# A change to a kernel

A Trainium2 kernel in Tile for eight cores. Each change is traced through the code before it is run; then its result is given, and at the end why.

## The inputs

From the reference program:

~~~python
kernel_name = 'mk_flamingo_gated_d1_seqx_r4_655735'
~~~

The reference program's inputs, by name, type and shape, before any split over the cores:

~~~text
x: bfloat16 [8, 112, 512]
ctx_512: bfloat16 [8, 375, 128]
g_xattn: bfloat16 [1]
g_ffn: bfloat16 [1]
L0_xattn_Wq: bfloat16 [2048, 512]
L0_xattn_w_kc_q: bfloat16 [16, 128, 384]
L0_xattn_w_kc_kv: bfloat16 [16, 128, 128]
L0_xattn_W_qr: bfloat16 [16, 384, 64]
L0_xattn_W_kr: bfloat16 [16, 128, 64]
L0_xattn_Wo: bfloat16 [512, 2048]
L0_ffn_router_w: bfloat16 [512, 8]
L0_ffn_w1: bfloat16 [8, 512, 1024]
L0_ffn_w2: bfloat16 [8, 1024, 1024]
L0_ffn_w3: bfloat16 [8, 1024, 512]
~~~

## The kernel

This version passes the check below. Parts that the changes do not touch are left out, as marked.

~~~python
import numpy as np
import ml_dtypes
from contextlib import ExitStack
import concourse.bass as bass
import concourse.tile as tile
from concourse import mybir
from concourse.masks import make_identity
BF = mybir.dt.bfloat16
F32 = mybir.dt.float32
ALU = mybir.AluOpType
ACT = mybir.ActivationFunctionType
ALL8 = ("core_a", "core_b", "hbm")
GROUPS = [list(range(8))]
B, S, D = 8, 112, 512
L, DC, DQ, R = 375, 128, 384, 64
# ... lines 16 to 24 stand in the diff
TP = 64 + W
KP = DC + 2
GW = 136
def input_shard_spec():
    return {
        "x": (None, ALL8, None),
        "L0_xattn_Wq": (ALL8, None),
        "L0_xattn_w_kc_q": (ALL8, None, None),
        "L0_xattn_w_kc_kv": (ALL8, None, None),
        "L0_xattn_W_qr": (ALL8, None, None),
        "L0_xattn_W_kr": (ALL8, None, None),
        "L0_xattn_Wo": (None, ALL8),
        "L0_ffn_w1": (ALL8, None, None),
        "L0_ffn_w2": (ALL8, None, None),
        "L0_ffn_w3": (ALL8, None, None),
    }
def _rope(length, dim):
    inv = 1.0 / 10000.0 ** (np.arange(0, dim, 2, dtype=np.float32) / dim)
    f = np.arange(length, dtype=np.float32)[:, None] * inv[None, :]
    return np.repeat(np.sin(f), 2, axis=-1), np.repeat(np.cos(f), 2, axis=-1)
def _tables():
    parts, cols, at = [], {}, 0
    def add(name, a):
        nonlocal at
        full = np.zeros((128, a.shape[1]), np.float32)
        full[: a.shape[0]] = a
        parts.append(full)
        cols[name] = (at, a.shape[1])
        at += a.shape[1]
    sin, cos = _rope(L, DC)
    sg = np.concatenate([-sin[:, : DC // 2], sin[:, DC // 2 :]], axis=1)
    add("kcos", cos.reshape(LP, LT * DC))
    add("ksin", sg.reshape(LP, LT * DC))
    sin, cos = _rope(S, DQ)
    h = DQ // 2
    rot = np.concatenate([sin[:, h:], -sin[:, :h]], axis=1)
    add("qcos", cos.T.reshape(3, 128, S).transpose(1, 0, 2).reshape(128, 3 * S))
    add("qsin", rot.T.reshape(3, 128, S).transpose(1, 0, 2).reshape(128, 3 * S))
    live = np.array([p < W or p >= 64 for p in range(TP)], np.float32)
    add("rank", (np.triu(np.ones((TP, TP), np.float32), 1) - 128.0 * np.eye(TP, dtype=np.float32)) * live[:, None])
    add("slot", np.tile(np.arange(T, dtype=np.float32) - 128.0, (128, 1)))
    add("live", np.tile(live[:, None], (1, 128)))
    return np.concatenate(parts, axis=1).astype(ml_dtypes.bfloat16), cols
def kernel(tc: tile.TileContext, ins: dict, outs: list) -> None:
# ... lines 69 to 73 left out
    sync_dep = mybir.DependencyInfo(mybir.DependencyClass.Sync, mybir.DependencyReason.DATA)
    with ExitStack() as st:
        const = st.enter_context(tc.tile_pool(name="const", bufs=1))
        wpool = st.enter_context(tc.tile_pool(name="wts", bufs=1))
        act = st.enter_context(tc.tile_pool(name="act", bufs=1))
        work = st.enter_context(tc.tile_pool(name="work", bufs=3))
        small = st.enter_context(tc.tile_pool(name="small", bufs=8))
        psum = st.enter_context(tc.tile_pool(name="psum", bufs=1, space=bass.MemoryType.PSUM))
        st.enter_context(tc.manual_schedule())
        banks = {"sc": 2, "st": 3, "px": 3}
        def ps(tag, dtype=F32):
            return psum.tile([128, 512 if dtype == F32 else 1024], dtype, tag=tag, name="ps", bufs=banks[tag])
        xo = act.tile([T, D], BF, name="xo")
        nc.sync.dma_start(out=xo[:], in_=ins["x"][:, :, :].flatten().rearrange("(p f) -> p f", p=T))
        ident_t = const.tile([128, 128], BF, name="ident")
        make_identity(nc, ident_t[:])
        ident = ident_t[:]
        mhalf = const.tile([128, 1], F32, name="mhalf")
        nc.gpsimd.memset(mhalf[:], -0.5)
        ones = const.tile([128, 128], BF, name="ones")
        nc.gpsimd.memset(ones[:], 1.0)
        idr = wpool.tile([128, 4, GW], BF, name="idr")
        for k in range(4):
            nc.gpsimd.tensor_copy(idr[:, k, 0:128], ident)
        wq = wpool.tile([128, 2, D], BF, name="wq")
        tab = const.tile([128, tab_np.shape[1]], BF, name="tab")
        t_ = {k: tab[:, a : a + n] for k, (a, n) in cols.items()}
        kvn = act.tile([LP, B, LT * DC], BF, name="kvn", tag="F")
        ctx_v = ins["ctx_512"][:, :, :].rearrange("b (p t) d -> p b (t d)", t=LT)
        k0, q0 = 2 * LT * DC, 2 * LT * DC + 6 * S
        wqr = wpool.tile([128, 2, 3, R], BF, name="wqr")
        wkr = wpool.tile([128, 2, R], BF, name="wkr")
        wcq = wpool.tile([128, 2, DQ], BF, name="wcq")
        wckv = wpool.tile([128, 2, DC], BF, name="wckv")
        wo = wpool.tile([128, 4, 256], BF, name="wo")
        rw = wpool.tile([128, 4, 8], BF, name="rw")
        gx = const.tile([128, 2], BF, name="gx")
        nc.scalar.dma_start(out=wq[:], in_=ins["L0_xattn_Wq"][:, :].rearrange("(h k) d -> k h d", k=128))
        nc.sync.dma_start(out=wqr[:], in_=ins["L0_xattn_W_qr"][:, :, :].rearrange("h (t p) r -> p h t r", p=128))
        nc.scalar.dma_start(out=wkr[:], in_=ins["L0_xattn_W_kr"][:, :, :].rearrange("h d r -> d h r"))
        nc.sync.dma_start(out=tab[:, 0:k0], in_=tab_d[:, 0:k0])
        nc.scalar.dma_start(out=kvn[:, 0:4, :], in_=ctx_v[:, 0:4, :])
        nc.sync.dma_start(out=wcq[:], in_=ins["L0_xattn_w_kc_q"][:, :, :].rearrange("h k q -> k h q"))
        nc.scalar.dma_start(out=tab[:, k0:q0], in_=tab_d[:, k0:q0])
        warm = const.tile([128, 1], F32, name="warm")
        nc.scalar.activation(warm[:], mhalf[:], ACT.Exp)
        late = [
            (kvn[:, 4:8, :], ctx_v[:, 4:8, :]),
            (wo[:], ins["L0_xattn_Wo"][:, :].rearrange("(t p) k -> p t k", p=128)),
            (wckv[:], ins["L0_xattn_w_kc_kv"][:, :, :].rearrange("h k d -> k h d")),
            (rw[:], ins["L0_ffn_router_w"][:, :].rearrange("(t p) e -> p t e", p=128)),
            (gx[:, 0:1], ins["g_xattn"][:].unsqueeze(0).to_broadcast([128, 1])),
            (gx[:, 1:2], ins["g_ffn"][:].unsqueeze(0).to_broadcast([128, 1])),
            (tab[:, q0:], tab_d[:, q0:]),
        ]
        def stats_of(parts):
            n = parts[0].shape[0]
            stats = small.tile([n, len(parts), 6], F32, name="stats")
            for i, p in enumerate(parts):
                nc.vector.bn_stats(stats[:, i, :], p)
            mv = small.tile([n, 2], F32, name="mv")
            nc.vector.bn_aggr(mv[:], stats[:].rearrange("p a b -> p (a b)"))
            rs = small.tile([n, 1], F32, name="rs")
            nc.vector.tensor_scalar(rs[:], mv[:, 1:2], 1e-5, None, ALU.add)
            last = nc.gpsimd.tensor_tensor(rs[:], rs[:], mhalf[:n, :], ALU.pow)
            return mv, rs, last
        kv = act.tile([LP, B, LT, KP], BF, name="kv")
        kvt = act.tile([128, B, LT * LP], BF, name="kvt", tag="H")
        wqt = wpool.tile([128, 4, 256], BF, name="wqt")
        xnt = [act.tile([128, 4, W], BF, name=f"xnt{w}") for w in range(2)]
        xall = [act.tile([128, 8, 4 * W], BF, name=f"xall{w}", tag=f"X{w}") for w in range(2)]
        gm = []
        def fold_scores(h):
            pt = ps("sc", BF)
            for t in range(3):
                nc.tensor.transpose(pt[:R, t * 128 : (t + 1) * 128], wqr[:, h, t, :], ident)
            nc.tensor.transpose(pt[:R, 384:512], wkr[:, h, :], ident)
            wt = work.tile([R, 768 + 128], BF, name="wt", bufs=2)
            nc.scalar.copy(wt[:, 384:896], pt[:R, 0:512])
            nc.scalar.copy(wt[:, 0:384], pt[:R, 0:384])
            g = wpool.tile([128, 6 * 128], BF, name=f"g{h}")
            for half in range(2):
                pg = ps("sc")
# ... lines 157 to 162 left out
        def rope_keys(eng, b0, nb):
# ... lines 164 to 168 left out
            for b in range(nb):
                src = kvn[:, b0 + b, :].rearrange("p (t d) -> p t d", d=DC)
# ... lines 171 to 179 left out
        def transpose_keys(b, copy):
            pt = ps("sc", BF)
# ... lines 182 to 189 left out
        with tc.collective(replica_groups=GROUPS, shared_outs=[xall[0][:], xall[1][:]], sems=2) as cc:
            heat = ps("st")
# ... lines 192 to 195 left out
            mv1, rs1, _ = stats_of([xo[:]])
            nc.vector.tensor_scalar(xn[:], xo[:], mv1[:, 0:1], rs1[:], ALU.subtract, ALU.mult)
            for h in range(2):
                pq = ps("sc", BF)
# ... lines 200 to 202 left out
            pt = ps("px", BF)
            for k in range(4):
                nc.tensor.transpose(pt[:, k * T : (k + 1) * T], xn[:, k * 128 : (k + 1) * 128], ident[:T, :T])
            for w in range(2):
                src = pt[:, : 4 * T].rearrange("p (k c) -> p k c", k=4)[:, :, w * W : (w + 1) * W]
                nc.vector.tensor_copy(xnt[w][:], src)
                inc = cc.remote_dma_broadcast_einops(
                    xall[w][:], xnt[w][:].rearrange("p k c -> p (k c)"), remote_sem=cc.sems[w], repeat="R p f -> S p R f"
                )
                cc.wait_inc(cc.sems[w], inc, acquire=[xall[w][:]])
            rope_keys(nc.vector, 0, 2)
            sent = fold_scores(0)
            for dst, src in late:
                ld = nc.sync.dma_start(out=dst, in_=src)
                tc.add_manual_dep(ld.ins, sent.ins.name, sync_dep, reason="behind the gather of x")
# ... lines 218 to 220 left out
        tg = const.tile([128, 2], F32, name="tg")
        mm = []
        xot = act.tile([128, 4 * T], BF, name="xot")
        def fold_router():
            nc.scalar.activation(tg[:], gx[:], ACT.Tanh)
            pw = ps("px")
            for k in range(4):
                nc.tensor.matmul(pw[:, 0:8], lhsT=ones[:], rhs=rw[:, k, :], start=k == 0, stop=k == 3)
            rwm = small.tile([128, 8], F32, name="rwm")
            nc.scalar.activation(rwm[:], pw[:, 0:8], ACT.Copy, scale=1.0 / D)
            for k in range(4):
                nc.gpsimd.tensor_tensor(idr[:, k, 128:GW], rw[:, k, :], rwm[:], ALU.subtract)
        def fold_out(h):
            pt = ps("px", BF)
            for t in range(4):
                nc.tensor.transpose(pt[:, t * 128 : (t + 1) * 128], wo[:, t, h * 128 : (h + 1) * 128], ident)
            wot = work.tile([128, 512], BF, name="wot", bufs=2)
            nc.scalar.copy(wot[:], pt[:, :512])
            return wot
        def fold_out2(h, wot):
            pm = ps("px")
            nc.tensor.matmul(pm[:], lhsT=wckv[:, h, :], rhs=wot[:], start=True, stop=True)
            m = wpool.tile([128, D], BF, name=f"m{h}")
            nc.vector.tensor_scalar(m[:], pm[:], tg[:, 0:1], None, ALU.mult)
            mm.append(m)
        def flip_own():
            pt = ps("px", BF)
            for k in range(4):
                nc.tensor.transpose(pt[:, k * T : (k + 1) * T], xo[:, k * 128 : (k + 1) * 128], ident[:T, :T])
            nc.scalar.copy(xot[:], pt[:, : 4 * T])
        qa = act.tile([128, B, 2, S], BF, name="qa")
        qhs = {}
        def project(h, w):
            pq = ps("px")
            for k in range(4):
                nc.tensor.matmul(
                    pq[:, :448],
                    lhsT=wqt[:, k, h * 128 : (h + 1) * 128],
                    rhs=xall[w][:, :, k * W : (k + 1) * W],
                    start=k == 0,
                    stop=k == 3,
                )
            qh = work.tile([128, 448], BF, name="qh")
            qhs[h, w] = qh
            return nc.scalar.copy(qh[:], pq[:, :448])
        qrs = {}
        def rotate(h, w):
            qr = work.tile([128, 2, 3, 448], BF, name="qr", bufs=2)
            qrs[h, w] = qr
            for t in range(3):
                pb = ps("st")
                nc.tensor.matmul(pb[:, :448], lhsT=wcq[:, h, t * 128 : (t + 1) * 128], rhs=qhs[h, w][:], start=True, stop=True)
                qb = work.tile([128, 448], BF, name="qb")
                nc.scalar.copy(qb[:], pb[:, :448])
                for half, nm in enumerate(("qcos", "qsin")):
                    tb = t_[nm][:, t * S : (t + 1) * S].rearrange("p (r j) -> p r j", j=J)
                    nc.vector.tensor_tensor(
                        qr[:, half, t, :].rearrange("p (r b j) -> p r b j", b=4, j=J),
                        qb[:].rearrange("p (r b j) -> p r b j", b=4, j=J),
                        tb.unsqueeze(2).to_broadcast([128, 8, 4, J]),
                        ALU.mult,
                    )
        def absorb(h, w):
            qr = qrs[h, w]
            pa = ps("px")
# ... lines 286 to 290 left out
            nc.scalar.copy(
# ... lines 292 to 296 left out
        def row_max(b):
            mx = small.tile([S, 2], F32, name="mx")
            for h in range(2):
                pc = ps("sc")
                nc.tensor.matmul(pc[:S, :L], lhsT=qa[:, b, h, :], rhs=kvt[:, b, :], start=True, stop=True)
                nc.vector.tensor_reduce(mx[:, h : h + 1], pc[:S, :L], mybir.AxisListType.X, ALU.max, negate=True)
            mxs[b] = mx
        def diagonal(b):
            dg = work.tile([S, 2, S], BF, name="dg")
            for h in range(2):
                nc.scalar.activation(dg[:, h, :], ident[:S, :S], ACT.Copy, scale=mxs[b][:, h : h + 1])
            dgs[b] = dg
        def exponents(b):
            pr = work.tile([LP, 2, LT, S], BF, name="pr")
            for h in range(2):
                st_ = ps("st")
                for t in range(LT):
                    o = st_[:LP, t * S : (t + 1) * S]
                    nc.tensor.matmul(
                        o, lhsT=kvt[:, b, t * LP : (t + 1) * LP], rhs=qa[:, b, h, :], start=t == 0, stop=False, skip_group_check=True
                    )
                nc.tensor.matmul(
                    st_[:LP, : LT * S],
                    lhsT=ones[:S, :LP],
                    rhs=dgs[b][:, h, :].unsqueeze(1).to_broadcast([S, LT, S]),
                    start=False,
                    stop=True,
                    skip_group_check=True,
                )
                nc.scalar.activation(pr[:, h, :, :].rearrange("p t s -> p (t s)"), st_[:LP, : LT * S], ACT.Exp)
            pts[b] = pr
        def context(b):
            px = ps("px")
            for h in range(2):
                for t in range(LT):
                    nc.tensor.matmul(
                        px[:S, h * 256 : h * 256 + DC + 1],
                        lhsT=pts[b][:, h, t, :],
                        rhs=kv[:, b, t, 0 : DC + 1],
                        start=t == 0,
                        stop=t == LT - 1,
                    )
            two = px[:S, :].rearrange("p (h c) -> p h c", h=2)
            rec = small.tile([S, 2], F32, name="rec")
            nc.vector.reciprocal(rec[:].unsqueeze(2), two[:, :, DC : DC + 1])
            cn = work.tile([S, 2, DC], BF, name="cn")
            nc.vector.tensor_tensor(cn[:], two[:, :, 0:DC], rec[:].unsqueeze(2).to_broadcast([S, 2, DC]), ALU.mult)
            cns[b] = cn
        def flip_context(b):
            pt = ps("px", BF)
            for h in range(2):
                nc.tensor.transpose(pt[:, h * S : (h + 1) * S], cns[b][:, h, :], ident[:S, :S])
            view = lambda a: a.rearrange("p (h r j) -> p h r j", h=2, j=J)
            nc.scalar.copy(cx[:, b // 4, :, :, b % 4, :], view(pt[:, : 2 * S]))
        po = [act.tile([128, 8, 4, W], BF, name=f"po{w}", tag=f"P{w}") for w in range(2)]
        pi = [act.tile([128, 32 * W + 8], BF, name=f"pi{w}", tag=f"I{w}") for w in range(2)]
        nc.gpsimd.memset(pi[0][:, 32 * W :], 0.0)
        def project_out(w, cc):
            for c in range(4):
                pp = ps("st")
                for h in range(2):
                    nc.tensor.matmul(
                        pp[:, :448],
                        lhsT=mm[h][:, c * 128 : (c + 1) * 128],
                        rhs=cx[:, w, h, :, :, :].rearrange("p r b j -> p (r b j)"),
                        start=h == 0,
                        stop=h == 1,
                    )
                src = pp[:, :448].rearrange("p (r q) -> p r q", r=8)
                if c % 2:
                    nc.scalar.copy(po[w][:, :, c, :], src)
                else:
                    nc.vector.tensor_copy(po[w][:, :, c, :], src)
            inc = cc.remote_dma_broadcast_einops(
                pi[w][:, : 32 * W].rearrange("p (r f) -> p r f", r=8),
                po[w][:].rearrange("p r c q -> p r (c q)"),
                remote_sem=cc.sems[w],
# ... lines 374 to 620 stand in the diff
            for w in range(2):
                p = slice(64 * w, 64 * w + W)
                nc.vector.tensor_copy(fo[p, 0:HW], fin[0][p, :HW])
                nc.scalar.copy(fo[p, HW:D], fin[1][p, :HW])
                inc = cc.remote_dma_broadcast_einops(fa[p, :, :], fo[p, :], remote_sem=cc.sems[w], repeat="R p f -> S p R f")
                cc.wait_inc(cc.sems[w], inc, acquire=[fa[p, :, :]])
        for b in range(B):
            eng = nc.sync if b % 2 else nc.scalar
            p0 = 64 * (b // 4) + J * (b % 4)
            eng.dma_start(out=out[b, :, :].rearrange("(r j) f -> j r f", j=J), in_=fa[p0 : p0 + J, :, :])
~~~

## The check

Each version is built for the chip and then run in the instruction-level simulator with its race detector on. The run must end, and the outputs must be finite and agree with the reference within bounds. A version can fail by a data race, a semaphore race, a deadlock, NaN or inf, wrong values, a read of memory that it has not written, or a refusal by the build. The simulator fills memory that was never written with NaN and refuses most reads of bytes that still belong to an earlier tile. Tile gives a tile its slot at its first write; tiles of one tag take their slots in the order in which the code first writes them, while other ready work may be reordered; a deadlock over slots is found when the kernel is built. The race detector takes semaphore waits and drains, with what follows from them, as order. Queue order serves between TensorE's matmuls and transposes, except in the row-tile case below; on another engine it does not order a compute instruction's write after an earlier compute instruction's read, whatever the distance. It also counts as data races, when nothing orders them, two engines on one PSUM bank and 32-partition quadrant, reads included; two matmuls from different row tiles of one tiling mode into one bank and quadrant; and two Pool instructions in which different Q7 cores both read or both write the same 16 partitions, the cores being counted from each operand's start partition. A wait on an engine's compute instruction covers its earlier compute instructions. Most reads of SBUF or PSUM bytes last written under another tensor's name are refused, padding included.

## Change 1, to the kernel above

~~~diff
--- before.py
+++ after.py
@@ -16,9 +16,9 @@
 LP, LT = 125, 3
 J = S // 8
 T = B * J
-CAP = 80
-NT = CAP // 16
-OV = S - CAP
+C0, C1 = 32, 48
+N0, N1 = C0 // 16, C1 // 16
+OV = S - C0 - C1
 NO = OV // 16
 HW = D // 2
 W = T // 2
@@ -374,247 +374,328 @@
                 rearrange="R p S f -> S p R f",
             )
             cc.wait_inc(cc.sems[w], inc, acquire=[pi[w][:, : 32 * W]])
+        rows = [slice(0, 64), slice(64, TP)]
+        x2 = act.tile([TP, D], F32, name="x2")
+        xn2 = act.tile([TP, D], BF, name="xn2")
+        stats2 = const.tile([TP, 2, 6], F32, name="stats2")
+        mv2 = const.tile([TP, 2], F32, name="mv2")
+        rs2 = const.tile([TP, 1], F32, name="rs2")
+        nb2 = const.tile([TP, 1], F32, name="nb2")
+        lgs = const.tile([TP, 2, 8], F32, name="lgs")
+        lg = const.tile([TP, 8], F32, name="lg")
+        top = const.tile([TP, 8], F32, name="top")
+        mask = const.tile([TP, 8], BF, name="mask")
+        mask1 = const.tile([TP, 8], BF, name="mask1")
+        oh0 = act.tile([64, 8, C0], BF, name="oh0")
+        oh1 = act.tile([TP, 8, C1 + OV], BF, name="oh1")
+        def sum_own(w):
+            m = 64 if w == 0 else W
+            p = rows[w]
+            for i in range(2):
+                p2 = ps("px")
+                for c in range(2):
+                    o = p2[p, GW * c : GW * (c + 1)]
+                    f = 2 * i + c
+                    x0 = f * T + w * W
+                    nc.tensor.matmul(o, lhsT=xot[:, x0 : x0 + m], rhs=idr[:, f, :], start=True, stop=False)
+                    for r in range(8):
+                        x0 = (4 * r + f) * W
+                        nc.tensor.matmul(o, lhsT=pi[w][:, x0 : x0 + m], rhs=idr[:, f, :], start=False, stop=r == 7)
+                v = p2[p, : 2 * GW].rearrange("p (c g) -> p c g", c=2)
+                nc.vector.tensor_reduce(
+                    lgs[p, i, :], v[:, :, 128:].rearrange("p c g -> p g c"), mybir.AxisListType.X, ALU.add
+                )
+                nc.scalar.copy(x2[p, i * HW : (i + 1) * HW].rearrange("p (c g) -> p c g", c=2), v[:, :, :128])
+        def pick(w):
+            p = rows[w]
+            nc.vector.tensor_tensor(lg[p, :], lgs[p, 0, :], lgs[p, 1, :], ALU.add)
+            nc.vector.max(top[p, :], lg[p, :])
+            nc.vector.tensor_scalar(mask[p, :], lg[p, :], top[p, 3:4], None, ALU.is_ge)
+            if w:
+                nc.vector.tensor_scalar(mask1[p, :], lg[p, :], top[p, 3:4], None, ALU.is_ge)
+            for i in range(2):
+                nc.vector.bn_stats(stats2[p, i, :], x2[p, i * HW : (i + 1) * HW])
+            nc.vector.bn_aggr(mv2[p, :], stats2[p, :, :].rearrange("p a b -> p (a b)"))
+            nc.vector.tensor_scalar(rs2[p, :], mv2[p, 1:2], 1e-5, None, ALU.add)
+            nc.gpsimd.tensor_tensor(rs2[p, :], rs2[p, :], mhalf[p, :], ALU.pow)
+        def place(w):
+            p = rows[w]
+            q = slice(0, p.stop)
+            pk = ps("sc")
+            nc.tensor.matmul(pk[q, 0:8], lhsT=t_["rank"][q, q], rhs=(mask1 if w else mask)[q, :], start=True, stop=True)
+            pos = small.tile([TP, 8], F32, name="pos")
+            nc.vector.tensor_copy(pos[q, :], pk[q, 0:8])
+            nc.vector.tensor_scalar(nb2[p, :], mv2[p, 0:1], rs2[p, :], -1.0, ALU.mult, ALU.mult)
+            nc.scalar.activation(xn2[p, :], x2[p, :], ACT.Identity, bias=nb2[p, :], scale=rs2[p, :])
+            oh = oh1 if w else oh0
+            n = oh.shape[2]
+            for e in range(8):
+                nc.vector.tensor_scalar(oh[q, e, :], t_["slot"][q, 0:n], pos[q, e : e + 1], None, ALU.is_equal)
+            if w == 0:
+                nc.vector.scalar_tensor_tensor(
+                    mask1[q, :], pos[q, :], float(C0 - 128), mask[q, :], op0=ALU.is_ge, op1=ALU.mult
+                )
+        xs0 = act.tile([128, 8, 4, C0], BF, name="xs0")
+        xr0 = act.tile([128, 8, 4, C0], BF, name="xr0")
+        xs1 = [act.tile([128, 8, 2, C1], BF, name=f"xs1{c}") for c in range(2)]
+        xr1 = [act.tile([128, 8, 2, C1], BF, name=f"xr1{c}") for c in range(2)]
+        xso = act.tile([128, 8, 4 * OV + 2], BF, name="xso")
+        xro = act.tile([128, 8, 4 * OV + 2], BF, name="xro")
+        def send(cc, i, dst, src, **kw):
+            inc = cc.remote_dma_broadcast_einops(dst, src, remote_sem=cc.sems[i], **kw)
+            cc.wait_inc(cc.sems[i], inc, acquire=[dst])
+        flat4 = lambda a: a[:].rearrange("p e m c -> p e (m c)")
+        def dispatch0(cc, i):
+            for m in range(0, 4, 2):
+                pg = ps("px")
+                for j in range(2):
+                    nc.tensor.matmul(
+                        pg[:, j * 8 * C0 : (j + 1) * 8 * C0],
+                        lhsT=xn2[0:64, (m + j) * 128 : (m + j + 1) * 128],
+                        rhs=oh0[:].rearrange("p e c -> p (e c)"),
+                        start=True,
+                        stop=True,
+                    )
+                dst = xs0[:, :, m : m + 2, :].rearrange("p e m c -> p m e c")
+                src = pg[:, : 16 * C0].rearrange("p (m e c) -> p m e c", m=2, e=8)
+                (nc.vector.tensor_copy if m else nc.scalar.copy)(dst, src)
+            send(cc, i, flat4(xr0), flat4(xs0), rearrange="R p S f -> S p R f")
+        def dispatch1(cc, i):
+            for m in range(4):
+                pg = ps("px")
+                nc.tensor.matmul(
+                    pg[:, : 8 * C1], lhsT=xn2[:, m * 128 : (m + 1) * 128], rhs=oh1[:, :, 0:C1], start=True, stop=True
+                )
+                src = pg[:, : 8 * C1].rearrange("p (e c) -> p e c", e=8)
+                (nc.scalar.copy if m % 2 else nc.vector.tensor_copy)(xs1[m // 2][:, :, m % 2, :], src)
+                if m % 2:
+                    send(cc, i + m // 2, flat4(xr1[m // 2]), flat4(xs1[m // 2]), rearrange="R p S f -> S p R f")
+        def dispatch_rest(cc, i):
+            pn = ps("sc")
+            nc.tensor.matmul(pn[:, 0:8], lhsT=t_["live"][:TP, :], rhs=mask1[:], start=True, stop=True)
+            nc.vector.tensor_copy(xso[:, :, 4 * OV : 4 * OV + 2], pn[:, 0:8].unsqueeze(2).to_broadcast([128, 8, 2]))
+            for m in range(4):
+                pg = ps("px")
+                nc.tensor.matmul(
+                    pg[:, : 8 * OV], lhsT=xn2[:, m * 128 : (m + 1) * 128], rhs=oh1[:, :, C1:], start=True, stop=True
+                )
+                nc.vector.tensor_copy(
+                    xso[:, :, m * OV : (m + 1) * OV], pg[:, : 8 * OV].rearrange("p (e c) -> p e c", c=OV)
+                )
+            send(cc, i, xro[:], xso[:], rearrange="R p S f -> S p R f")
+        w1 = wpool.tile([128, 4, 1024], BF, name="w1")
+        w2 = wpool.tile([128, 8, 1024], BF, name="w2")
+        w3 = wpool.tile([128, 8, D], BF, name="w3")
+        def layer1(get, w, h1):
+            per = 512 // w
+            for m in range(0, 8, per):
+                pf = ps("st")
+                for j in range(per):
+                    for k in range(4):
+                        nc.tensor.matmul(
+                            pf[:, j * w : (j + 1) * w],
+                            lhsT=w1[:, k, (m + j) * 128 : (m + j + 1) * 128],
+                            rhs=get(k).rearrange("p r (t j) -> p t r j", j=16),
+                            start=k == 0,
+                            stop=k == 3,
+                        )
+                nc.scalar.activation(h1[:, m : m + per, :].rearrange("p m c -> p (m c)"), pf[:, : per * w], ACT.Silu)
+        def layer2(h1, w, h2, ms=range(8)):
+            for m in ms:
+                pf = ps("st")
+                for k in range(8):
+                    nc.tensor.matmul(
+                        pf[:, :w], lhsT=w2[:, k, m * 128 : (m + 1) * 128], rhs=h1[:, k, :], start=k == 0, stop=k == 7
+                    )
+                nc.scalar.activation(h2[:, m, :], pf[:, :w], ACT.Silu)
+        def layer3(h2, t, dst):
+            pf = ps("st")
+            for k in range(8):
+                nc.tensor.matmul(
+                    pf[:], lhsT=h2[:, k, t * 128 : (t + 1) * 128], rhs=w3[:, k, :], start=k == 0, stop=k == 7
+                )
+            nc.vector.tensor_copy(dst, pf[:])
+        ybo = act.tile([128, NO, D], BF, name="ybo")
+        nc.gpsimd.memset(ybo[:], 0.0)
         after = project(0, 0)
+        for w, nm in ((w1, "w1"), (w2, "w2"), (w3, "w3")):
+            ld = nc.sync.dma_start(out=w[:], in_=ins["L0_ffn_" + nm][0, :, :].rearrange("(t p) i -> p t i", p=128))
+            tc.add_manual_dep(ld.ins, after.ins.name, sync_dep, reason="behind the gather of x")
         project(1, 0)
         rotate(0, 0)
         transpose_keys(0, nc.scalar.copy)
         rotate(1, 0)
-        project(0, 1)
         absorb(0, 0)
         transpose_keys(2, nc.vector.tensor_copy)
-        rotate(0, 1)
-        project(1, 1)
         absorb(1, 0)
         rope_keys(nc.vector, 4, 2)
+        row_max(0)
+        project(0, 1)
+        diagonal(0)
+        row_max(1)
+        exponents(0)
+        diagonal(1)
+        project(1, 1)
+        fold_router()
+        row_max(2)
+        exponents(1)
+        diagonal(2)
+        context(0)
+        wot0 = fold_out(0)
+        row_max(3)
+        exponents(2)
+        diagonal(3)
+        context(1)
+        flip_context(0)
+        wot1 = fold_out(1)
+        exponents(3)
+        rotate(0, 1)
+        fold_out2(0, wot0)
+        context(2)
+        flip_context(1)
         rotate(1, 1)
+        context(3)
+        flip_context(2)
+        fold_out2(1, wot1)
         absorb(0, 1)
         transpose_keys(4, nc.scalar.copy)
+        flip_context(3)
         absorb(1, 1)
         transpose_keys(6, nc.vector.tensor_copy)
-        wots = []
-        extra = {
-            0: lambda: fold_router(),
-            1: lambda: wots.append(fold_out(0)),
-            2: lambda: wots.append(fold_out(1)),
-            3: lambda: fold_out2(0, wots[0]),
-            4: lambda: fold_out2(1, wots[1]),
-            7: lambda: project_out(0, cc),
-            8: lambda: flip_own(),
-        }
         with tc.collective(
-            replica_groups=GROUPS, shared_outs=[pi[0][:, : 32 * W], pi[1][:, : 32 * W]], sems=2
+            replica_groups=GROUPS, shared_outs=[pi[0][:, : 32 * W], flat4(xr0)], sems=2
         ) as cc:
-            for i in range(B + 3):
-                if i < B:
-                    row_max(i)
-                if 1 <= i <= B:
-                    exponents(i - 1)
-                if i < B:
-                    diagonal(i)
-                if 2 <= i <= B + 1:
-                    context(i - 2)
-                if i >= 3:
-                    flip_context(i - 3)
-                if i in extra:
-                    extra[i]()
+            project_out(0, cc)
+            row_max(4)
+            flip_own()
+            diagonal(4)
+            row_max(5)
+            exponents(4)
+            diagonal(5)
+            row_max(6)
+            exponents(5)
+            diagonal(6)
+            context(4)
+            row_max(7)
+            exponents(6)
+            diagonal(7)
+            context(5)
+            flip_context(4)
+            sum_own(0)
+            pick(0)
+            exponents(7)
+            context(6)
+            flip_context(5)
+            place(0)
+            context(7)
+            flip_context(6)
+            dispatch0(cc, 1)
+            flip_context(7)
+        h10 = act.tile([128, 8, 8 * C0], BF, name="h10")
+        h20 = act.tile([128, 8, 8 * C0], BF, name="h20")
+        h11 = act.tile([128, 8, 8 * C1], BF, name="h11", tag="H")
+        h21 = act.tile([128, 8, 8 * C1], BF, name="h21")
+        with tc.collective(
+            replica_groups=GROUPS,
+            shared_outs=[pi[1][:, : 32 * W], flat4(xr1[0]), flat4(xr1[1]), xro[:]],
+            sems=4,
+        ) as cc:
             project_out(1, cc)
-        w1 = wpool.tile([128, 4, 1024], BF, name="w1")
-        w2 = wpool.tile([128, 8, 1024], BF, name="w2")
-        w3 = wpool.tile([128, 8, D], BF, name="w3")
-        for w, nm in ((w1, "w1"), (w2, "w2"), (w3, "w3")):
-            ld = nc.sync.dma_start(out=w[:], in_=ins["L0_ffn_" + nm][0, :, :].rearrange("(t p) i -> p t i", p=128))
-            tc.add_manual_dep(ld.ins, after.ins.name, sync_dep, reason="behind the gather of x")
-        p2 = [ps("st"), ps("st")]
-        for w in range(2):
-            m = 64 if w == 0 else W
-            for c in range(4):
-                a = GW * (c % 2)
-                o = p2[c // 2][64 * w : 64 * w + m, a : a + GW]
-                x0 = c * T + w * W
-                nc.tensor.matmul(o, lhsT=xot[:, x0 : x0 + m], rhs=idr[:, c, :], start=True, stop=False)
-                for r in range(8):
-                    x0 = (4 * r + c) * W
-                    nc.tensor.matmul(o, lhsT=pi[w][:, x0 : x0 + m], rhs=idr[:, c, :], start=False, stop=r == 7)
-        half = lambda i: p2[i][:TP, : 2 * GW].rearrange("p (c g) -> p c g", c=2)
-        lgs = small.tile([TP, 2, 8], F32, name="lgs")
-        for i in range(2):
-            nc.vector.tensor_reduce(
-                lgs[:, i, :], half(i)[:, :, 128:].rearrange("p c g -> p g c"), mybir.AxisListType.X, ALU.add
-            )
-        lg = small.tile([TP, 8], F32, name="lg")
-        nc.vector.tensor_tensor(lg[:], lgs[:, 0, :], lgs[:, 1, :], ALU.add)
-        top = small.tile([TP, 8], F32, name="top")
-        nc.vector.max(top[:], lg[:])
-        mask = small.tile([TP, 8], BF, name="mask")
-        nc.vector.tensor_scalar(mask[:], lg[:], top[:, 3:4], None, ALU.is_ge)
-        pk = ps("px")
-        nc.tensor.matmul(pk[:TP, 0:8], lhsT=t_["rank"][:TP, :], rhs=mask[:], start=True, stop=True)
-        mv2, rs2, _ = stats_of([half(i)[:, c, :128] for i in range(2) for c in range(2)])
-        pos = small.tile([TP, 8], F32, name="pos")
-        nc.vector.tensor_copy(pos[:], pk[:TP, 0:8])
-        oh = act.tile([TP, 8, S], BF, name="oh")
-        for e in range(4):
-            nc.vector.tensor_scalar(oh[:, e, :], t_["slot"][:TP, :], pos[:, e : e + 1], None, ALU.is_equal)
-        nb = small.tile([TP, 1], F32, name="nb")
-        nc.vector.tensor_scalar(nb[:], mv2[:, 0:1], rs2[:], -1.0, ALU.mult, ALU.mult)
-        for e in range(4, 8):
-            nc.vector.tensor_scalar(oh[:, e, :], t_["slot"][:TP, :], pos[:, e : e + 1], None, ALU.is_equal)
-        xn2 = act.tile([TP, D], BF, name="xn2")
-        two = lambda a, c: a[:, c * HW : (c + 1) * HW].rearrange("p (c g) -> p c g", c=2)
-        for c in range(2):
-            nc.scalar.activation(two(xn2, c), half(c)[:, :, :128], ACT.Identity, bias=nb[:], scale=rs2[:])
+            layer1(lambda k: xr0[:, :, k, :], 8 * C0, h10)
+            sum_own(1)
+            pick(1)
+            layer2(h10, 8 * C0, h20, range(0, 2))
+            place(1)
+            layer2(h10, 8 * C0, h20, range(2, 5))
+            dispatch1(cc, 1)
+            layer2(h10, 8 * C0, h20, range(5, 8))
+            dispatch_rest(cc, 3)
+            yb = [act.tile([128, n, D], BF, name=f"yb{i}") for i, n in enumerate((N0, 2, N1 - 2))]
+            yr = [act.tile([128, n, D], BF, name=f"yr{i}") for i, n in enumerate((N0, 2, N1 - 2))]
+            yro = act.tile([128, NO, D], BF, name="yro")
+            for t in range(N0):
+                layer3(h20, t, yb[0][:, t, :])
+        pat = "R (S j) f -> S (R j) f"
+        flat = lambda a: a[:].rearrange("p t f -> p (t f)")
+        ogp0 = act.tile([64, N0, 8, 16], BF, name="ogp0")
+        ogp1 = act.tile([TP, N1 + NO, 8, 16], BF, name="ogp1")
+        pgt0 = act.tile([128, N0, 64], BF, name="pgt0")
+        pgt1 = act.tile([128, N1 + NO, TP], BF, name="pgt1")
         x2h = act.tile([TP, D], BF, name="x2h")
         x2l = act.tile([TP, D], BF, name="x2l")
-        def keep_residual():
-            for c in range(2):
-                nc.vector.tensor_copy(two(x2h, c), half(c)[:, :, :128])
-                nc.vector.tensor_tensor(two(x2l, c), half(c)[:, :, :128], two(x2h, c), ALU.subtract)
-        xs = [act.tile([128, 8, 2, CAP], BF, name=f"xs{c}") for c in range(2)]
-        xr = [act.tile([128, 8, 2, CAP], BF, name=f"xr{c}") for c in range(2)]
-        xso = act.tile([128, 8, 4 * OV + 2], BF, name="xso")
-        xro = act.tile([128, 8, 4 * OV + 2], BF, name="xro")
-        with tc.collective(replica_groups=GROUPS, shared_outs=[xr[0][:], xr[1][:], xro[:]], sems=3) as cc:
-            for m in range(4):
-                for n in range(2):
-                    pg = ps("sc")
-                    nc.tensor.matmul(
-                        pg[:, : 4 * CAP],
-                        lhsT=xn2[:, m * 128 : (m + 1) * 128],
-                        rhs=oh[:, 4 * n : 4 * n + 4, 0:CAP],
-                        start=True,
-                        stop=True,
+        with tc.collective(replica_groups=GROUPS, shared_outs=[yr[0][:], yr[1][:], yr[2][:], yro[:]], sems=4) as cc:
+            send(cc, 0, flat(yr[0]), flat(yb[0]), rearrange=pat)
+            nc.gpsimd.tensor_copy(x2h[:], x2[:])
+            nc.gpsimd.tensor_tensor(x2l[:], x2[:], x2h[:], ALU.subtract)
+            layer1(lambda k: xr1[k // 2][:, :, k % 2, :], 8 * C1, h11)
+            layer2(h11, 8 * C1, h21)
+            xo1 = small.tile([1, 1], F32, name="xo1")
+            nc.vector.tensor_reduce(xo1[:], xro[0:1, :, 4 * OV], mybir.AxisListType.X, ALU.max)
+            cnt = small.tile([1, 1], mybir.dt.int32, name="cnt")
+            nc.vector.tensor_copy(cnt[:], xo1[:])
+            most = nc.values_load(cnt[0:1, 0:1], min_val=0, max_val=T)
+            h1o = act.tile([128, 8, 8 * OV], BF, name="h1o", tag="X0")
+            h2o = act.tile([128, 8, 8 * OV], BF, name="h2o", tag="X1")
+            with tc.If(most > C1):
+                layer1(lambda k: xro[:, :, k * OV : (k + 1) * OV], 8 * OV, h1o)
+                layer2(h1o, 8 * OV, h2o)
+                for t in range(NO):
+                    layer3(h2o, t, ybo[:, t, :])
+            send(cc, 3, flat(yro), flat(ybo), rearrange=pat)
+            ng = small.tile([TP, 1], F32, name="ng")
+            nc.vector.tensor_scalar(ng[:], top[:, 0:1], rs2[:], -1.0, ALU.mult, ALU.mult)
+            el = small.tile([TP, 8], F32, name="el")
+            nc.scalar.activation(el[:], lg[:], ACT.Exp, bias=ng[:], scale=rs2[:])
+            nc.vector.tensor_tensor(el[:], el[:], mask[:], ALU.mult)
+            gs = small.tile([TP, 1], F32, name="gs")
+            nc.vector.tensor_reduce(gs[:], el[:], mybir.AxisListType.X, ALU.add)
+            gr = small.tile([TP, 1], F32, name="gr")
+            nc.vector.reciprocal(gr[:], gs[:])
+            nc.vector.tensor_scalar(el[:], el[:], gr[:], tg[:TP, 1:2], ALU.mult, ALU.mult)
+            for oh, og in ((oh0, ogp0), (oh1, ogp1)):
+                n = og.shape[0]
+                for e in range(8):
+                    nc.vector.tensor_scalar(
+                        og[:, :, e, :], oh[:, e, :].rearrange("p (t j) -> p t j", j=16), el[:n, e : e + 1], None, ALU.mult
                     )
-                    dst = xs[m // 2][:, 4 * n : 4 * n + 4, m % 2, :]
-                    srcv = pg[:, : 4 * CAP].rearrange("p (e c) -> p e c", c=CAP)
-                    if n:
-                        nc.scalar.copy(dst, srcv)
-                    else:
-                        nc.vector.tensor_copy(dst, srcv)
-                if m % 2:
-                    c = m // 2
-                    inc = cc.remote_dma_broadcast_einops(
-                        xr[c][:].rearrange("p e m c -> p e (m c)"),
-                        xs[c][:].rearrange("p e m c -> p e (m c)"),
-                        remote_sem=cc.sems[c],
-                        rearrange="R p S f -> S p R f",
-                    )
-                    cc.wait_inc(cc.sems[c], inc, acquire=[xr[c][:]])
-            pn = ps("px")
-            nc.tensor.matmul(pn[:, 0:8], lhsT=t_["live"][:TP, :], rhs=mask[:], start=True, stop=True)
-            nc.vector.tensor_copy(xso[:, :, 4 * OV : 4 * OV + 2], pn[:, 0:8].unsqueeze(2).to_broadcast([128, 8, 2]))
-            for m in range(4):
-                pg = ps("sc")
-                nc.tensor.matmul(
-                    pg[:, : 8 * OV], lhsT=xn2[:, m * 128 : (m + 1) * 128], rhs=oh[:, :, CAP:S], start=True, stop=True
-                )
-                nc.vector.tensor_copy(
-                    xso[:, :, m * OV : (m + 1) * OV], pg[:, : 8 * OV].rearrange("p (e c) -> p e c", c=OV)
-                )
-            inc = cc.remote_dma_broadcast_einops(xro[:], xso[:], remote_sem=cc.sems[2], rearrange="R p S f -> S p R f")
-            cc.wait_inc(cc.sems[2], inc, acquire=[xro[:]])
-        ng = small.tile([TP, 1], F32, name="ng")
-        nc.vector.tensor_scalar(ng[:], top[:, 0:1], rs2[:], -1.0, ALU.mult, ALU.mult)
-        el = small.tile([TP, 8], F32, name="el")
-        nc.scalar.activation(el[:], lg[:], ACT.Exp, bias=ng[:], scale=rs2[:])
-        gs = small.tile([TP, 1], F32, name="gs")
-        nc.vector.tensor_tensor(el[:], el[:], mask[:], ALU.mult)
-        nc.vector.tensor_reduce(gs[:], el[:], mybir.AxisListType.X, ALU.add)
-        gr = small.tile([TP, 1], F32, name="gr")
-        nc.vector.reciprocal(gr[:], gs[:])
-        nc.vector.tensor_scalar(el[:], el[:], gr[:], tg[:TP, 1:2], ALU.mult, ALU.mult)
-        keep_residual()
-        ogp = act.tile([TP, NT + NO, 8, 16], BF, name="ogp")
-        for e in range(8):
-            nc.vector.tensor_scalar(
-                ogp[:, :, e, :], oh[:, e, :].rearrange("p (t j) -> p t j", j=16), el[:, e : e + 1], None, ALU.mult
-            )
-        pgt = act.tile([128, NT + NO, TP], BF, name="pgt")
-        def flip_gates():
+            layer3(h21, 0, yb[1][:, 0, :])
+            layer3(h21, 1, yb[1][:, 1, :])
+            send(cc, 1, flat(yr[1]), flat(yb[1]), rearrange=pat)
             pt = ps("sc", BF)
-            for t in range(NT + NO):
+            for t in range(N0):
                 nc.tensor.transpose(
-                    pt[:, t * TP : (t + 1) * TP], ogp[:, t, :, :].rearrange("p e j -> p (e j)"), ident[:TP, :TP]
-                )
-            nc.vector.tensor_copy(pgt[:].rearrange("p t c -> p (t c)"), pt[:, : (NT + NO) * TP])
-        def expert(rows, n_parts, cap, h1, h2):
-            own = 8 // n_parts
-            w = own * cap
-            for n in range(n_parts):
-                for m in range(8):
-                    pf = ps("sc")
-                    for k in range(4):
+                    pt[:, t * 64 : (t + 1) * 64], ogp0[:, t, :, :].rearrange("p e j -> p (e j)"), ident[:64, :64]
+                )
+            nc.vector.tensor_copy(pgt0[:].rearrange("p t c -> p (t c)"), pt[:, : N0 * 64])
+            pt = ps("sc", BF)
+            for t in range(N1 + NO):
+                nc.tensor.transpose(
+                    pt[:, t * TP : (t + 1) * TP], ogp1[:, t, :, :].rearrange("p e j -> p (e j)"), ident[:TP, :TP]
+                )
+            nc.vector.tensor_copy(pgt1[:].rearrange("p t c -> p (t c)"), pt[:, : (N1 + NO) * TP])
+            fin = [ps("px"), ps("px")]
+            parts = [(ident[:TP, :TP], x2h[:]), (ident[:TP, :TP], x2l[:])]
+            parts += [(pgt0[:, t, :], yr[0][:, t, :]) for t in range(N0)]
+            parts += [(pgt1[:, N1 + t, :], yro[:, t, :]) for t in range(NO)]
+            parts += [(pgt1[:, t, :], yr[1 + t // 2][:, t % 2, :]) for t in range(N1)]
+            def combine(lo, hi):
+                for i in range(lo, hi):
+                    l, r = parts[i]
+                    m = l.shape[1]
+                    for c in range(2):
                         nc.tensor.matmul(
-                            pf[:, :w], lhsT=w1[:, k, m * 128 : (m + 1) * 128], rhs=rows(k, n), start=k == 0, stop=k == 3
+                            fin[c][:m, :HW],
+                            lhsT=l,
+                            rhs=r[:, c * HW : (c + 1) * HW],
+                            start=i == 0,
+                            stop=i == len(parts) - 1,
+                            skip_group_check=True,
                         )
-                    nc.scalar.activation(h1[:, m, n * w : (n + 1) * w], pf[:, :w], ACT.Silu)
-            for n in range(n_parts):
-                for m in range(8):
-                    pf = ps("sc")
-                    for k in range(8):
-                        nc.tensor.matmul(
-                            pf[:, :w],
-                            lhsT=w2[:, k, m * 128 : (m + 1) * 128],
-                            rhs=h1[:, k, n * w : (n + 1) * w],
-                            start=k == 0,
-                            stop=k == 7,
-                        )
-                    nc.scalar.activation(
-                        h2[:, m, :, n * own : (n + 1) * own, :].rearrange("p t r j -> p r t j"),
-                        pf[:, :w].rearrange("p (r t j) -> p r t j", r=own, j=16),
-                        ACT.Silu,
-                    )
-        def last_layer(h2, t, dst):
-            pf = ps("sc")
-            for k in range(8):
-                nc.tensor.matmul(
-                    pf[:], lhsT=h2[:, k, t, :, :].rearrange("p r j -> p (r j)"), rhs=w3[:, k, :], start=k == 0, stop=k == 7
-                )
-            nc.vector.tensor_copy(dst, pf[:])
-        h1 = act.tile([128, 8, 8 * CAP], BF, name="h1", tag="H")
-        h2 = act.tile([128, 8, NT, 8, 16], BF, name="h2")
-        fin = [ps("px"), ps("px")]
-        for c in range(2):
-            for i, part in enumerate((x2h, x2l)):
-                nc.tensor.matmul(
-                    fin[c][:TP, :HW], lhsT=ident[:TP, :TP], rhs=part[:, c * HW : (c + 1) * HW], start=i == 0, stop=False
-                )
-        expert(lambda k, n: xr[k // 2][:, 4 * n : 4 * n + 4, k % 2, :], 2, CAP, h1, h2)
-        flip_gates()
-        ybo = act.tile([128, NO, D], BF, name="ybo")
-        nc.gpsimd.memset(ybo[:], 0.0)
-        xo1 = small.tile([1, 1], F32, name="xo1")
-        nc.vector.tensor_reduce(xo1[:], xro[0:1, :, 4 * OV], mybir.AxisListType.X, ALU.max)
-        cnt = small.tile([1, 1], mybir.dt.int32, name="cnt")
-        nc.vector.tensor_copy(cnt[:], xo1[:])
-        most = nc.values_load(cnt[0:1, 0:1], min_val=0, max_val=T)
-        h1o = act.tile([128, 8, 8 * OV], BF, name="h1o", tag="X0")
-        h2o = act.tile([128, 8, NO, 8, 16], BF, name="h2o", tag="X1")
-        with tc.If(most > CAP):
-            expert(lambda k, n: xro[:, :, k * OV : (k + 1) * OV], 1, OV, h1o, h2o)
-            for t in range(NO):
-                last_layer(h2o, t, ybo[:, t, :])
-        yb = [act.tile([128, n, D], BF, name=f"yb{n}") for n in (3, 2)]
-        yr = [act.tile([128, n, D], BF, name=f"yr{n}", tag=f"I{3 - n}") for n in (3, 2)]
-        yro = act.tile([128, NO, D], BF, name="yro")
-        pat = "R (S j) f -> S (R j) f"
-        flat = lambda a: a[:].rearrange("p t f -> p (t f)")
-        with tc.collective(replica_groups=GROUPS, shared_outs=[yr[0][:], yr[1][:], yro[:]], sems=3) as cc:
-            inc = cc.remote_dma_broadcast_einops(flat(yro), flat(ybo), remote_sem=cc.sems[2], rearrange=pat)
-            cc.wait_inc(cc.sems[2], inc, acquire=[yro[:]])
-            t = 0
-            for c, n in enumerate((3, 2)):
-                for i in range(n):
-                    last_layer(h2, t, yb[c][:, i, :])
-                    t += 1
-                inc = cc.remote_dma_broadcast_einops(flat(yr[c]), flat(yb[c]), remote_sem=cc.sems[c], rearrange=pat)
-                cc.wait_inc(cc.sems[c], inc, acquire=[yr[c][:]])
-        rows = [yro[:, t, :] for t in range(NO)] + [yr[0][:, t, :] for t in range(3)] + [yr[1][:, t, :] for t in range(2)]
-        lhs = [pgt[:, NT + t, :] for t in range(NO)] + [pgt[:, t, :] for t in range(NT)]
-        for i, (l, r) in enumerate(zip(lhs, rows)):
-            for c in range(2):
-                nc.tensor.matmul(
-                    fin[c][:TP, :HW], lhsT=l, rhs=r[:, c * HW : (c + 1) * HW], start=False, stop=i == len(rows) - 1
-                )
+            combine(0, 2 + N0)
+            for t in range(2, N1):
+                layer3(h21, t, yb[2][:, t - 2, :])
+            send(cc, 2, flat(yr[2]), flat(yb[2]), rearrange=pat)
+            combine(2 + N0, len(parts))
         fo = act.tile([TP, D], BF, name="fo")
         fa = act.tile([TP, 8, D], BF, name="fa", tag="F")
         with tc.collective(replica_groups=GROUPS, shared_outs=[fa[:]], sems=2) as cc:
~~~

### Trace

1. The diff, in order:
   - Constants: `CAP`, `NT` become `C0, C1 = 32, 48`, `N0, N1 = 2, 3`. `OV = 112-80 = 32`, `NO = 2`. J=14, T=112, W=56, TP=120.
   - Routing is split by token half: `sum_own`, `pick`, `place`, using `x2`, `xn2`, `lgs`, `mask`, `mask1`, `oh0`, `oh1`; PSUM tags "px" and "sc".
   - Dispatch buffers `xs0/xr0`, `xs1/xr1`, `xso/xro`; helper `send(cc, i, ...)`; `dispatch0`, `dispatch1`, `dispatch_rest`.
   - Expert layers `layer1..3` on "st"; `ybo` memset and weight loads are moved up.
   - The attention schedule is reordered, with `project_out(0, cc)` once batches 0 to 3 are done.
   - Collective two: shared `pi[0]`, `xr0`, `sems=2`. Collective three: `pi[1]`, `xr1[0]`, `xr1[1]`, `xro`, `sems=4`. Collective four: `yr[0..2]`, `yro`, `sems=4`.
   - Tags: "H" goes to `h11`, "X0"/"X1" to `h1o`/`h2o`; `yr` leaves "I0"/"I1". `combine` splits the final accumulation.

2. Attention order. Does `row_max(0)` have its operands? `absorb(0, 0)` and `absorb(1, 0)` come first and serve batches 0 to 3; `transpose_keys(0)` and `(2)` precede too. `row_max(4)` follows both second absorbs and `transpose_keys(4)`, `(6)`. The internals of transposition and absorption are left out but unchanged. `qh` has three slots and four tiles: `project(1, 1)` reuses the slot of `qhs[0,0]`, whose reader `rotate(0, 0)` is earlier. `qr` has two slots: `rotate(0, 1)` comes after `absorb(0, 0)`, and `rotate(1, 1)` after `absorb(1, 0)`. No slot cycle.

3. `project_out(0)` needs `cx[:,0]`, `mm[0]` and `mm[1]`. `flip_context(3)` and `fold_out2(1, wot1)` stand above it, and `fold_router` fills `tg` before `fold_out2`. For w=1, `flip_context(7)` ends collective two. Operands are all written.

4. `sum_own(0)` bounds. m=64; the last x0 is (4*7+3)*56 = 1736, ending at 1800, which equals 32*56+8. The eight pad columns are zeroed by `nc.gpsimd.memset(pi[0][:, 32 * W :], 0.0)`. In `xot`, 3*112+64 = 400 of 448. For w=1, m=56 ends at 1792 and `xot` at 336+56+56 = 448. In a bank, group c=1 starts after c=0 has finished, so its `start=True` clears bits and not data; the PSUM page of the Trainium skill states that.

5. Routing with the split. Can a token be lost? `place(0)` gives a selected token position-128, matched to slots 0..31 in `oh0`. `mask1` takes positions at or above 32-128 times the mask, at most 56-32 = 24 tokens. `place(1)` adds at most 56: 80 in all, and `oh1` holds 48+32 = 80. Rows 56..63 can carry mask 1, but `rank` rows are multiplied by `live`, so their result is nonnegative while slots are all negative. No slot matches. `mask1[0:64]` is written by `place(0)` and `mask1[64:120]` by `pick(1)`, so the K=120 matmul reads only written rows.

6. Shapes. `dispatch0`: two groups of 8*32 = 256 columns fill 512. `dispatch1`: 384 columns. `layer1` with w=256 puts two groups in a bank, with w=384 one. `layer1` orders tokens as (t, r, j), so 128-column slices in `layer3` match `pat` and the (e, j) gate rows. `h11` is 6144 bytes on "H" after the last `kvt` reader, `row_max`/`exponents(7)`.

7. The final accumulation. `fin[c]` starts at i=0 over 120 partitions, clearing all four quadrants. `pgt0` parts write 64 rows, the rest 120, and the last part is `pgt1` with `stop`. "px" has three banks and nothing asks for one after `fin`. Each send in collective four has its own index: 0, 3, 1, 2.

8. Semaphores of collective two: `project_out(0, cc)` uses `cc.sems[w]`, index 0; `dispatch0(cc, 1)` uses index 1. `sems=2`. Distinct.

9. Semaphores of collective three. `project_out(1, cc)` has `remote_sem=cc.sems[w]` and `cc.wait_inc(cc.sems[w], inc, acquire=[pi[w][:, : 32 * W]])` with w=1, so index 1. Then `dispatch1(cc, 1)` calls `send(cc, i + m // 2, ...)`: at m=1, index 1; at m=3, index 2. `dispatch_rest(cc, 3)` takes index 3. Index 0 is never used, and index 1 carries two exchanges, `pi[1]` and `xr1[0]`.

10. Can the second exchange's increments meet the first wait? Take cores A, B and C. A's `dispatch1` depends on `sum_own(1)` on A, which needs all eight `pi[1]` pieces to have arrived at A, B's and C's pieces included. It does not need C's piece to have arrived at B. So A may broadcast `xr1[0]` to B and raise B's `sems[1]` while B still lacks C's `pi[1]` piece. B's first threshold can then be filled by seven pieces of one exchange and one of the other.

11. Does any line between them order this? The collective is entered once, before `project_out(1)`, so its entry handshake only frees the destinations. `layer1`, `sum_own(1)`, `layer2` and `place(1)` are local to each core, and no other exchange lies between the two sends. The DMA page of the Trainium skill describes the same arithmetic for two DMAs in flight on one semaphore: a later DMA's completions fill the count of the earlier wait. A cumulative second threshold would not close it, since the first wait counts without knowing the sender's phase.

12. Weighing. Routing, bounds and slots close on printed lines. The shared `cc.sems[1]` in collective three stands: two broadcasts to the same core with no cross-core order, and a wait that either can meet. It follows from the code on every schedule, and the detector would meet it before any wrong value from an incomplete `pi[1]`. The `tc.If` inside an open collective is a lesser unknown. The forecast is a semaphore race.

Verdict before the run: it fails with a semaphore race (chance of passing: 6 in 100).

### Result

The version failed with a semaphore race.

~~~text
concourse.bass_interp.WorkerRaceCondition: Worker process crashed during simulation: 1 (exit code 1), 2 (exit code 1), 3 (exit code 1), 4 (exit code 1), 5 (exit code 1), 6 (exit code 1), 7 (exit code 1), 8 (exit code 1)
Worker 1 raised bass_rust.SemaphoreRace: core 2 (I-1106) increments semaphore 106:collective_5_88 from 18 to 20 and is ordered neither after PE (I-2773)'s wait for it >= 16 nor after core 0 (I-943) (incremented it to 2), core 6 (I-943) (incremented it to 4), core 2 (I-943) (incremented it to 6), core 7 (I-943) (incremented it to 8), core 4 (I-943) (incremented it to 10), core 3 (I-943) (incremented it to 12), core 5 (I-943) (incremented it to 14), core 1 (I-943) (incremented it to 16), which that wait counted: on hardware it may land first and be what that wait saw instead.
(The other workers' errors are in this exception's `raised`, and on stderr.)
~~~

## Trying a fix

Steps 9 and 10 found it: I-943's eight increments to 16 fit the `pi[1]` push, PE (I-2773)'s wait; core 2's I-1106, 18 to 20, fits `xr1[0]` on the same `cc.sems[1]`. `project_out` needs its own slot; index 0 is free in both its collectives.

~~~diff
--- before.py
+++ after.py
@@ -371,8 +371,8 @@
                 pi[w][:, : 32 * W].rearrange("p (r f) -> p r f", r=8),
                 po[w][:].rearrange("p r c q -> p r (c q)"),
-                remote_sem=cc.sems[w],
+                remote_sem=cc.sems[0],
                 rearrange="R p S f -> S p R f",
             )
-            cc.wait_inc(cc.sems[w], inc, acquire=[pi[w][:, : 32 * W]])
+            cc.wait_inc(cc.sems[0], inc, acquire=[pi[w][:, : 32 * W]])
         rows = [slice(0, 64), slice(64, TP)]
         x2 = act.tile([TP, D], F32, name="x2")
~~~

Collective three then uses indices 0, 1, 2 and 3 once each under `sems=4`, and collective two keeps 0 and 1. Each wait for 16 counts only its own eight pushes of 2. No buffer, bank or instruction order changes. What remains is a second fault behind the first: Pool instructions starting at partition 64, the `tc.If` inside an open collective, or the split routing, none of which the stopped run confirmed to its end. Chance of passing: 82 in 100.

The patched version passed the check.

The pass confirms that separate slots close the race and that the routing, PSUM use and `tc.If` hold in the simulator; the patched version was not run on a chip. The patch cures the fault, adds no order and gives up no overlap. In collective two index 0 is free only in the sense that no send other than `project_out(0, cc)` uses it. Other printed sends show no second shared slot.

## Why change 1 failed

The rule comes from the message: a remote increment that a wait did not count must be ordered after that wait or after the increments it counted. `cc.wait_inc` holds no engine by default, and its count holds this core's later accesses to the acquired buffer. Neither orders a peer's push to this core after this core's wait.

Before the change, both `pi` pushes had a collective of their own with one slot each, and the `xr` pushes had slots in the next one.

On a chip harm is possible, though not run: the message says the increment may land first on hardware, the matmul would then read an incomplete `pi[1]`, and the DMA page reports stale reads for two DMAs sharing a semaphore.

The trace in hindsight. Steps 9 and 10 decided it, and both hold: the first finds the slot that two exchanges share, the second the count that mixes them.

Step 11's "its entry handshake only frees the destinations" rests on unseen builder behaviour, and step 2's batch coverage of `absorb` and `transpose_keys` on left-out lines.

The patched version keeps the routing, the final accumulation and the `tc.If` inside the open collective, and it passes the check, so none of the three, the lesser unknown of step 12 included, makes it fail.

To carry over. When a change gathers several pushes into one collective, tabulate the slot index of every send, offsets such as `i + m // 2` included. If two share a slot, look for an order across cores that puts every sender's second push after the first exchange's wait, or after the increments which that wait counts.
